# A change to a kernel

A Trainium2 kernel in raw Bass. Each change is traced through the code before it is run; then its result is given, and at the end why.

## The inputs

From the reference program:

~~~python
kernel_name = 'mk_perceiver_d1_seqx_r2_e166c1'
~~~

The reference program's inputs, by name, type and shape:

~~~text
x: float32 [4, 128, 512]
ctx_1024: float32 [4, 2048, 512]
L0_xattn_Wq: float32 [512, 512]
L0_xattn_bq: float32 [512]
L0_xattn_Wk: float32 [512, 512]
L0_xattn_bk: float32 [512]
L0_xattn_Wv: float32 [512, 512]
L0_xattn_bv: float32 [512]
L0_xattn_Wo: float32 [512, 512]
L0_xattn_bo: float32 [512]
L0_attn_w_qkv: float32 [1536, 512]
L0_attn_b_qkv: float32 [1536]
L0_ffn_Wr: float32 [512, 8]
L0_ffn_br: float32 [8]
L0_ffn_W1: float32 [8, 512, 1024]
L0_ffn_b1: float32 [8, 1024]
L0_ffn_W2: float32 [8, 1024, 512]
L0_ffn_b2: float32 [8, 512]
~~~

## The kernel

This version passes the check below. Parts that the changes do not touch are left out, as marked.

~~~python
import concourse.bass as bass
from concourse import mybir
from contextlib import ExitStack
F32 = mybir.dt.float32
F32R = mybir.dt.float32r
I32 = mybir.dt.int32
U32 = mybir.dt.uint32
ALU = mybir.AluOpType
ACT = mybir.ActivationFunctionType
AX = mybir.AxisListType.X
P = 128
NB, L, D = 4, 128, 512
S = 2048
H, DH = 16, 32
E, F = 8, 1024
C = D // P
G = 4
SB = 256
BLK = S // SB
TPB = SB // P
T = S // P
HALF = 64
J = F // P
SCALE = float(DH) ** -0.5
EPS = 1e-5
OVER = (NB * L - 1) // P
STEPS = E + OVER
def program(nc, x, ctx_t, wq, bq, wk, bk, wv, bv, wo, bo, wqkv_t, bqk, bv2, wr, br, w1, b1, w2, b2, out):
    es = ExitStack()
    with es:
        heads_d = nc.dram_tensor("local_heads", (NB, H, L, DH), F32, kind="Internal").ap()
        slots_x = nc.dram_tensor("slots_x", (STEPS * P, D), F32, kind="Internal").ap()
        slots_y = nc.dram_tensor("slots_y", (STEPS * P, D), F32, kind="Internal").ap()
        top = [-(-nc.sbuf_base // 32) * 32]
        at = {}
        def place(name, shape, dt, offset=None):
            size = 4
            for k in shape[1:]:
                size *= k
            if offset is None:
                offset = top[0]
                top[0] += -(-size // 32) * 32
            at[name] = offset
            return nc.alloc_sbuf_tensor_at(name, list(shape), dt, offset=offset)
# ... lines 45 to 64 left out
        x_sb = place("x_sb", [P, NB, D], F32)
# ... lines 66 to 77 left out
        before = place("before", [P, P], F32)
        ones = place("ones", [P, P], F32)
# ... lines 80 to 95 left out
        mean_all = place("mean_all", [P, NB], F32)
        rstd_all = place("rstd_all", [P, NB], F32)
        logits = place("logits", [P, NB, E], F32)
        assert top[0] <= nc.sbuf_usable_end, (top[0], nc.sbuf_usable_end)
        wkv_raw = place("wkv_raw", [P, 2, C, D], F32, at["e_sb"])
# ... lines 101 to 106 left out
        high = [at["w2_2"] + 4 * J * D]
        def over(name, shape, dt=F32):
            size = 4
            for k in shape[1:]:
                size *= k
            t = place(name, shape, dt, high[0])
            high[0] += -(-size // 32) * 32
            assert high[0] <= at["wo_sb"]
            return t
        b1_sb = [over(f"b1_{i}", [P, J]) for i in range(3)]
        b2_sb = [over(f"b2_{i}", [P, D]) for i in range(3)]
        xs = [over(f"xs_{i}", [P, D]) for i in range(3)]
        y_sb = [over(f"y_{i}", [P, D]) for i in range(2)]
        xs_t = over("xs_t", [P, C, P])
        h_sb = over("h_sb", [P, F])
        h_t = over("h_t", [P, J, P])
        xf = over("xf", [P, NB, D])
        yg = over("yg", [P, NB, D])
        oh = over("oh", [P, NB, E])
        oh_idx = over("oh_idx", [P, NB, E])
        iota_e = over("iota_e", [P, E])
        r_a = over("r_a", [P, NB, E])
        r_b = over("r_b", [P, NB, E])
        pref = over("pref", [P, 2, NB * E])
        base = over("base", [P, NB, E])
        cnt = over("cnt", [P, E])
        ov = over("ov", [P, 3, E])
        cum = over("cum", [P, 2, E])
        tok = over("tok", [P, 6, NB])
        slot_i = over("slot_i", [P, NB], I32)
        maxl = over("maxl", [P, NB])
        rp = over("rp", [P, NB])
        plan = over("plan", [P, 4])
        plan_i = over("plan_i", [P, 4], I32)
        def bank(name, shape):
            return es.enter_context(nc.psum_tensor(name, shape, F32))
        ps_proj = [bank(f"ps_proj{i}", [P, 512]) for i in range(2)]
        ps_s = [bank(f"ps_s{i}", [P, G, L]) for i in range(G)]
        ps_pv = bank("ps_pv", [P, G, L])
        ps_m = bank("ps_m", [P, 512])
        ps_m4 = ps_m[:, :].rearrange("p (g l) -> p g l", g=G)
        def sem(name):
            return es.enter_context(nc.semaphore(name))
        x0_in, x_in, wk_in, wv_in, wq_in, consts_in, late_in, wqkv_in, wo_in, bo_in = (sem(n) for n in (
            "x0_in", "x_in", "wk_in", "wv_in", "wq_in", "consts_in", "late_in", "wqkv_in", "wo_in", "bo_in"))
        ctx_in = [sem("ctx_in0"), sem("ctx_in1")]
        masks, consts_set = sem("masks"), sem("consts_set")
        zeroed, xs_zeroed = sem("zeroed"), sem("xs_zeroed")
        y_zeroed = sem("y_zeroed")
        dve_own, pool_own = sem("dve_own"), sem("pool_own")
        var_ready, rstd_ready, xn_ready, xt_done, xt_ready = (sem(n) for n in (
            "var_ready", "rstd_ready", "xn_ready", "xt_done", "xt_ready"))
        q_done, qf_ready, wkv_split, qd_ready, qd_zeroed = (sem(n) for n in (
            "q_done", "qf_ready", "wkv_split", "qd_ready", "qd_zeroed"))
        x_biased, kd_zeroed, p_zeroed, ot_done, ot_ready = (sem(n) for n in (
            "x_biased", "kd_zeroed", "p_zeroed", "ot_done", "ot_ready"))
        ctx_high = sem("ctx_high")
        pair_in = [sem("pair_in0"), sem("pair_in1")]
        ctx_split, k_done, v_done, k_ready, v_ready = (sem(n) for n in (
            "ctx_split", "k_done", "v_done", "k_ready", "v_ready"))
        s_done, max_done, exp_done, rz_ready, vs_ready, pv_done = (sem(n) for n in (
            "s_done", "max_done", "exp_done", "rz_ready", "vs_ready", "pv_done"))
        attn_ready, wo_done, x1n_ready, tr_done, tr_ready = (sem(n) for n in (
            "attn_ready", "wo_done", "x1n_ready", "tr_done", "tr_ready"))
        qkv2_done, qkv2_ready, s2_done, s2_read, s2_ready, p2_exp, p2_ready = (sem(n) for n in (
            "qkv2_done", "qkv2_ready", "s2_done", "s2_read", "s2_ready", "p2_exp", "p2_ready"))
        pt_done, pt_ready, o2_done, o2_read, heads_out, heads_in = (sem(n) for n in (
            "pt_done", "pt_ready", "o2_done", "o2_read", "heads_out", "heads_in"))
        lg_done, lg_taken, lg_ready = sem("lg_done"), sem("lg_taken"), sem("lg_ready")
        oh_ready, pref_done, plan_ready, xf_ready, scattered = (sem(n) for n in (
            "oh_ready", "pref_done", "plan_ready", "xf_ready", "scattered"))
        up_in = [sem("up_in0"), sem("up_in1")]
        down_in = [sem("down_in0"), sem("down_in1")]
        xs_in = [sem("xs_in0"), sem("xs_in1")]
        y_out = [sem("y_out0"), sem("y_out1")]
        xst_done, xst_ready, h_done, h_ready, ht_done, ht_ready, y_done, y_ready = (sem(n) for n in (
            "xst_done", "xst_ready", "h_done", "h_ready", "ht_done", "ht_ready", "y_done", "y_ready"))
        o_w_in, o_xs_in = sem("o_w_in"), sem("o_xs_in")
        gathered, out_ready, stored = sem("gathered"), sem("out_ready"), sem("stored")
        block = es.enter_context(nc.Block())
        DVE_CHAIN = 31
        def wait(eng, s, value):
            if not isinstance(value, int) or value > 0:
                eng.wait_ge(s, value)
        FIRST, AFTER = -TPB - 1, T - TPB - 1
        AT_WO, AT_X1, AT_Q, AT_K, AT_V, AT_S, AT_P, AT_O, AT_X2, AT_LG = 2, 3, 4, 5, 6, 7, 13, 21, 25, 25
        AT_SUM, AT_X2_IN = 12, 23
        AT_NORM = {2: 1, 8: 2, 14: 3}
        AT_BIAS = 20
        @block.sync
        def _(sp):
            sp.dma_start(x_sb[:, 0, :], x[0]).then_inc(x0_in, 16)
            sp.dma_start(wkv_raw[:, 0], wk.rearrange("(c p) n -> p c n", p=P)).then_inc(wk_in, 16)
            def load_ctx(n, b):
                wait(sp, v_done, n * T + TPB * (b - 1))
                sp.dma_start(ctx_raw[:, b % 2, :], ctx_t[n, b]).then_inc(ctx_in[b % 2], 16)
            def load_pairs(n, b, tiles=range(TPB)):
                for i in tiles:
                    if i:
                        wait(sp, s_done, n * T * G + (TPB * b + i - 1) * G)
                    else:
                        sp.wait_ge(k_ready, n * 2 * BLK + 2 * b + 2)
                    for pair in range(2):
# ... lines 210 to 213 left out
            def local_heads(n):
                sp.wait_ge(o2_read, n + 1)
                sp.dma_start(heads_d[n].rearrange("h t d -> t h d"),
                             o2[:, :].rearrange("t (h d) -> t h d", d=DH)).then_inc(heads_out, 16)
                sp.wait_ge(heads_out, n * 16 + 16)
                sp.dma_start(mixed[:, :], heads_d[n].rearrange("h t d -> (h t d)").rearrange("(p c) -> p c", c=D)
                             ).then_inc(heads_in, 16)
# ... lines 221 to 226 left out
            sp.dma_start(bv_row[:, :], bv.partition_broadcast(P)).then_inc(consts_in, 16)
            sp.dma_start(x_sb[:, 1:NB, :], x[1:NB].rearrange("n t d -> t n d")).then_inc(x_in, 16)
            load_pairs(0, 0)
            sp.dma_start(bo_row[:, :], bo.partition_broadcast(P)).then_inc(bo_in, 16)
# ... lines 231 to 257 left out
            def load_up(s, e, arrived):
                sp.dma_start(w1_sb[s][:, :, :], w1[e].rearrange("(c p) h -> p c h", p=P)).then_inc(arrived, 16)
                sp.dma_start(b1_sb[s][:, :], b1[e]).then_inc(arrived, 16)
            def load_down(s, e, arrived):
                sp.dma_start(w2_sb[s][:, :, :], w2[e].rearrange("(j p) d -> p j d", p=P)).then_inc(arrived, 16)
                sp.dma_start(b2_sb[s][:, :], b2[e].partition_broadcast(P)).then_inc(arrived, 16)
            def load_slots(s, i, arrived):
                sp.dma_start(xs[s][:, :], slots_x[i * P:(i + 1) * P, :] if isinstance(i, int)
                             else slots_x.rearrange("(i p) d -> i p d", p=P)[i]).then_inc(arrived, 16)
            sp.wait_ge(v_done, NB * T)
            sp.wait_ge(s_done, NB * T * G)
# ... lines 269 to 275 left out
            load_slots(1, 1, xs_in[1])
            sp.wait_ge(plan_ready, 1)
            n_over = sp.value_load(plan_i[0:1, OVER:OVER + 1], min_val=0, max_val=OVER)
            with sp.If(n_over > 0):
                e = sp.value_load(plan_i[0:1, 0:1], min_val=0, max_val=E - 1)
                load_up(2, e, o_w_in)
                load_down(2, e, o_w_in)
# ... lines 283 to 286 left out
                    sp.wait_ge(ht_ready, 4 * i + 2 * s - 2)
                    load_up(s, 2 * i + s, up_in[s])
                    load_slots(s, 2 * i + s, xs_in[s])
                    sp.wait_ge(y_ready, 2 * i + s - 1)
                    load_down(s, 2 * i + s, down_in[s])
            with sp.If(n_over > 1):
                with sp.Fori(1, n_over) as i:
                    sp.wait_ge(y_ready, i + E)
                    e = sp.value_load(plan_i[0:1, bass.ds(i, 1)], min_val=0, max_val=E - 1)
                    load_up(2, e, o_w_in)
                    load_down(2, e, o_w_in)
                    load_slots(2, i + E, o_xs_in)
            sp.wait_ge(out_ready, 1)
            sp.dma_start(out.rearrange("n t d -> t n d"), yg[:, :, :]).then_inc(stored, 16)
            sp.wait_ge(stored, 16)
        @block.gpsimd
        def _(pool):
            nc.gpsimd.memset(ident[:, :], 0.0).then_inc(pool_own, 1)
            nc.gpsimd.memset(ones[:, :], 1.0).then_inc(pool_own, 1)
            nc.gpsimd.memset(power[:, :], -0.5).then_inc(pool_own, 1)
            pool.wait_ge(pool_own, 3)
            nc.gpsimd.affine_select(out=ident[:, :], in_=ident[:, :], compare_op=ALU.not_equal, fill=1.0,
                                    base=0, pattern=[[-1, P]], channel_multiplier=1).then_inc(masks, 1)
            nc.gpsimd.affine_select(out=before[:, :], in_=ones[:, :], compare_op=ALU.is_gt, fill=0.0,
                                    base=0, pattern=[[1, P]], channel_multiplier=-1).then_inc(masks, 1)
            def inverse_root(k):
                pool.wait_ge(var_ready, k + 1)
                nc.gpsimd.tensor_tensor(out=rstd[:, :], in0=var_eps[:, :], in1=power[:, :], op=ALU.pow
                                        ).then_inc(rstd_ready, 1)
# ... lines 316 to 318 left out
            def split_low(n, b):
                wait(pool, ctx_high, n * BLK + b + 1)
                nc.gpsimd.tensor_tensor(out=ctx_lo[:, b % 2, :], in0=ctx_raw[:, b % 2, :],
                                        in1=ctx_hi[:, b % 2, :].bitcast(F32), op=ALU.subtract
                                        ).then_inc(ctx_split, 1)
            def scale_v(n, t):
                pool.wait_ge(v_ready, n * T + t + 1)
                pool.wait_ge(rz_ready, n * T + t + 1)
                wait(pool, pv_done, n * T + t - 1)
                nc.gpsimd.tensor_tensor(
                    out=v_scaled[:, t % 2, :].rearrange("p (h d) -> p h d", d=DH),
                    in0=v_raw[:, t % 4, :].rearrange("p (h d) -> p h d", d=DH),
                    in1=rz[:, t % 2, :].unsqueeze(2).to_broadcast([P, H, DH]), op=ALU.mult).then_inc(vs_ready, 1)
            def batch(n, first):
                if first < 0:
                    split_low(n, 0)
# ... lines 335 to 367 left out
            pool.wait_ge(y_zeroed, 16)
            pool.wait_ge(xf_ready, 1)
            for n in range(NB):
                nc.gpsimd.indirect_dma_start(
                    out=slots_x, out_offset=bass.IndirectOffsetOnAxis(ap=slot_i[:, n:n + 1].bitcast(U32), axis=0),
                    in_=xf[:, n, :], in_offset=None).then_inc(scattered, 16)
            with pool.Fori(0, E // 2) as i:
                for s in range(2):
                    pool.wait_ge(y_ready, 2 * i + s + 1)
                    pool.dma_start(ys[2 * i + s], y_sb[s][:, :]).then_inc(y_out[s], 16)
            for s in range(2):
                pool.wait_ge(y_out[s], 16 * (E // 2 + 1))
            n_over = pool.value_load(plan_i[0:1, OVER:OVER + 1], min_val=0, max_val=OVER)
            with pool.If(n_over > 0):
                with pool.Fori(0, n_over) as i:
                    pool.wait_ge(y_ready, i + E + 1)
                    pool.dma_start(ys[i + E], y_sb[0][:, :]).then_inc(y_out[0], 16)
                    pool.wait_ge(y_out[0], i * 16 + 16 + 16 * (E // 2 + 1))
            for n in range(NB):
                nc.gpsimd.indirect_dma_start(
                    out=yg[:, n, :], out_offset=None, in_=slots_y,
                    in_offset=bass.IndirectOffsetOnAxis(ap=slot_i[:, n:n + 1].bitcast(U32), axis=0)
                ).then_inc(gathered, 16)
        @block.scalar
        def _(act):
            def exps(n, t):
                wait(act, pv_done, n * T + t - 1)
                for g in range(G):
                    act.wait_ge(max_done, n * T * G + t * G + g + 1)
                    for k in range(G):
                        h = G * g + k
                        last = nc.scalar.activation(e_sb[:, t % 2, h * L:(h + 1) * L], ps_s[g][:, k, :], ACT.Exp,
                                                    bias=nmax[:, t % 2, h:h + 1], scale=1.0,
                                                    accum_out=zsum[:, t % 2, h:h + 1])
                    last.then_inc(exp_done, 1)
            def split_high(n, b):
                act.wait_ge(ctx_in[b % 2], (n * (BLK // 2) + b // 2) * 16 + 16)
                wait(act, v_done, n * T + TPB * (b - 1))
                nc.scalar.activation(ctx_hi[:, b % 2, :], ctx_raw[:, b % 2, :], ACT.Copy).then_inc(ctx_high, 1)
            def local_exp(n):
                act.wait_ge(s2_ready, n + 1)
                nc.scalar.activation(s2[:, :, :], s2[:, :, :], ACT.Exp, scale=SCALE).then_inc(p2_exp, 1)
            def batch(n, first):
                if first < 0:
                    split_high(n, 0)
                for t in range(first, AFTER):
                    exps(n, t)
                    if t % 2 == 0 and t // 2 + 2 < BLK:
                        split_high(n, t // 2 + 2)
                    if first < 0 and t == AT_SUM // 2 - 1:
                        local_exp(n - 1)
            split_high(0, 0)
            split_high(0, 1)
            batch(0, 0)
            with act.Fori(1, NB) as n:
                batch(n, FIRST)
            for t in range(AFTER, T):
                exps(NB - 1, t)
            local_exp(NB - 1)
            act.wait_ge(lg_ready, 1)
            nc.scalar.activation(r_b[:, :, :], r_a[:, :, :], ACT.Exp).then_inc(lg_ready, 1)
            def take_h(k):
                for half in range(2):
                    act.wait_ge(h_done, 2 * k + half + 1)
                    if half == 0:
                        wait(act, ht_done, 2 * k)
                    nc.scalar.activation(h_sb[:, half * 512:(half + 1) * 512],
                                         ps_s[half][:, :, :].rearrange("p g l -> p (g l)"), ACT.Copy
                                         ).then_inc(h_ready, 1)
            take_h(0)
            with act.Fori(1, E) as k:
                take_h(k)
            n_over = act.value_load(plan_i[0:1, OVER:OVER + 1], min_val=0, max_val=OVER)
            with act.If(n_over > 0):
                with act.Fori(0, n_over) as i:
                    take_h(i + E)
        @block.vector
        def _(dve):
            own = [0, 0]
            def link(ins):
                own[1] += 1
                ins.then_inc(dve_own, 1)
                dve.wait_ge(dve_own, own[0] + own[1])
            def norm(row, k, ready):
# ... lines 452 to 458 left out
                dve.wait_ge(rstd_ready, k + 1)
                nc.vector.tensor_scalar(xn[:, :], xn[:, :], rstd[:, :], None, ALU.mult).then_inc(ready, 1)
            def take_xt(n):
                dve.wait_ge(xt_done, n + 1)
                wait(dve, q_done, n)
                nc.vector.tensor_copy(xn_t[:, :, :], ps_m4).then_inc(xt_ready, 1)
            def take_q(n):
                dve.wait_ge(q_done, n + 1)
                for g in range(G):
                    last = nc.vector.tensor_scalar(qf[:, g, n * L:(n + 1) * L], ps_m4[:, g, :], bq_col[:, g:g + 1],
                                                   SCALE, ALU.add, ALU.mult)
                last.then_inc(qf_ready, 1)
# ... lines 471 to 479 left out
            def split_weights(i, arrived, hi, lo):
                dve.wait_ge(arrived, 16)
                link(nc.vector.tensor_copy(hi[:, :, :], wkv_raw[:, i]))
                nc.vector.tensor_tensor(lo[:, :, :], wkv_raw[:, i], hi[:, :, :].bitcast(F32), ALU.subtract
                                        ).then_inc(wkv_split, 1)
            def queries(n):
                wait(dve, s_done, n * T * G)
                dve.wait_ge(qd_zeroed, 2)
                dve.wait_ge(qf_ready, n + 1) if isinstance(n, int) else dve.wait_ge(qf_ready, NB)
                for k in range(G):
                    r = slice(DH * k, DH * (k + 1))
# ... lines 491 to 516 left out
            def take_v(n, t):
                dve.wait_ge(v_done, n * T + t + 1)
                wait(dve, vs_ready, n * T + t - 3)
                nc.vector.tensor_tensor(v_raw[:, t % 4, :], ps_proj[t % 2][:, :], bv_row[:, :], ALU.add
                                        ).then_inc(v_ready, 1)
            def maxima(n, t):
                for g in range(G):
                    dve.wait_ge(s_done, n * T * G + t * G + g + 1)
                    nc.vector.tensor_reduce(nmax[:, t % 2, G * g:G * (g + 1)], ps_s[g][:, :, :], AX, ALU.max,
                                            negate=True).then_inc(max_done, 1)
            def sums(n, t):
                dve.wait_ge(exp_done, n * T * G + (t + 1) * G)
                nc.vector.reciprocal(rz[:, t % 2, :], zsum[:, t % 2, :]).then_inc(rz_ready, 1)
            def take_attn(n):
                dve.wait_ge(xs_zeroed, 16 * STEPS)
                dve.wait_ge(y_zeroed, 16)
                dve.wait_ge(y_out[0], 16)
                dve.wait_ge(y_out[1], 16)
                dve.wait_ge(pv_done, n * T + T)
                nc.vector.tensor_copy(attn_t[:, :, :], ps_pv[:, :, :]).then_inc(attn_ready, 1)
            def local(n, place):
                row = cur[:, :]
                last_batch = isinstance(n, int)
                def in_bank(g):
                    return ps_s[g][:, :, :] if last_batch else ps_m4
# ... lines 542 to 587 left out
                def take_p(g):
                    dve.wait_ge(pt_done, n * G + g + 1)
                    nc.vector.tensor_copy(p_t_last[:, g] if last_batch else p_t[:, :, :], in_bank(g)
                                          ).then_inc(pt_ready, 1)
                def take_heads(g):
                    dve.wait_ge(o2_done, n * G + g + 1)
                    nc.vector.tensor_copy(attn_t[:, g, :], in_bank(g)[:, 0, :]).then_inc(ot_ready, 1)
# ... lines 595 to 616 left out
                if place == AT_LG:
                    dve.wait_ge(lg_done, n + 1)
                    nc.vector.tensor_tensor(logits[:, n, :], ps_m[:, 0:E], br_row[:, :], ALU.add).then_inc(lg_taken, 1)
            def batch(n, first):
                for t in range(first, AFTER):
                    b = t // 2 + 1
# ... lines 623 to 642 left out
            def chain(value, used):
                own[0], own[1] = value, used
            dve.wait_ge(x0_in, 16)
            norm(x_sb[:, 0, :], 0, xn_ready)
            split_weights(0, wk_in, wk_hi, wk_lo)
            take_xt(0)
# ... lines 649 to 658 left out
                chain((n - 1) * DVE_CHAIN + start, 0)
                batch(n, FIRST)
                assert own[1] == DVE_CHAIN, own
            chain(start + (NB - 1) * DVE_CHAIN, 0)
            for t in range(AFTER, T):
                maxima(NB - 1, t)
                sums(NB - 1, t - 1)
                if t == AFTER:
                    take_v(NB - 1, T - 2)
                    take_v(NB - 1, T - 1)
            sums(NB - 1, T - 1)
            take_attn(NB - 1)
            for place in range(2 * AFTER):
                local(NB - 1, place)
            dve.wait_ge(lg_taken, NB)
            link(nc.vector.tensor_reduce(maxl[:, :], logits[:, :, :], AX, ALU.max))
            wide = maxl[:, :].unsqueeze(2).to_broadcast([P, NB, E])
            nc.vector.tensor_tensor(r_a[:, :, :], logits[:, :, :], wide, ALU.subtract).then_inc(lg_ready, 1)
            link(nc.vector.tensor_tensor(oh[:, :, :], logits[:, :, :], wide, ALU.is_ge))
            for e in range(E):
                last = nc.vector.memset(iota_e[:, e:e + 1], float(e - E))
            link(last)
            iota_w = iota_e[:, :].unsqueeze(1).to_broadcast([P, NB, E])
            link(nc.vector.tensor_tensor(oh_idx[:, :, :], oh[:, :, :], iota_w, ALU.mult))
            link(nc.vector.tensor_reduce(maxl[:, :], oh_idx[:, :, :], AX, ALU.min))
            nc.vector.tensor_tensor(oh[:, :, :], iota_w, wide, ALU.is_equal).then_inc(oh_ready, 1)
            dve.wait_ge(lg_ready, 2)
            link(nc.vector.tensor_reduce(tok[:, 0, :], r_b[:, :, :], AX, ALU.add))
            link(nc.vector.reciprocal(rp[:, :], tok[:, 0, :]))
            dve.wait_ge(pref_done, 1)
            nc.vector.tensor_copy(pref[:, 0, :], ps_proj[0][:, 0:NB * E])
            link(nc.vector.tensor_copy(pref[:, 1, :], ps_proj[0][:, NB * E:2 * NB * E]))
            whole = pref[:, 1, :].rearrange("p (n e) -> p n e", e=E)
            link(nc.vector.memset(base[:, 0, :], 0.0))
            for n in range(1, NB):
                link(nc.vector.tensor_tensor(base[:, n, :], base[:, n - 1, :], whole[:, n - 1, :], ALU.add))
            link(nc.vector.tensor_tensor(cnt[:, :], base[:, NB - 1, :], whole[:, NB - 1, :], ALU.add))
            link(nc.vector.tensor_tensor(base[:, :, :], base[:, :, :],
                                         pref[:, 0, :].rearrange("p (n e) -> p n e", e=E), ALU.add))
            link(nc.vector.tensor_tensor(oh_idx[:, :, :], oh[:, :, :], base[:, :, :], ALU.mult))
            link(nc.vector.tensor_reduce(tok[:, 1, :], oh_idx[:, :, :], AX, ALU.add))
            for i in range(OVER):
                last = nc.vector.tensor_scalar(ov[:, i, :], cnt[:, :], float((i + 1) * P), None, ALU.is_gt)
            link(last)
            link(nc.vector.tensor_tensor(ov[:, 0, :], ov[:, 0, :], ov[:, 1, :], ALU.add))
            link(nc.vector.tensor_tensor(ov[:, 0, :], ov[:, 0, :], ov[:, 2, :], ALU.add))
            link(nc.vector.tensor_copy(cum[:, 0, 0:1], ov[:, 0, 0:1]))
            for e in range(1, E):
                link(nc.vector.tensor_tensor(cum[:, 0, e:e + 1], cum[:, 0, e - 1:e], ov[:, 0, e:e + 1], ALU.add))
            link(nc.vector.tensor_tensor(cum[:, 1, :], cum[:, 0, :], ov[:, 0, :], ALU.subtract))
            for i in range(OVER):
                link(nc.vector.tensor_scalar(ov[:, 1, :], cum[:, 0, :], float(i), None, ALU.is_le))
                link(nc.vector.tensor_reduce(plan[:, i:i + 1], ov[:, 1, :], AX, ALU.add))
            link(nc.vector.tensor_scalar(plan[:, 0:OVER], plan[:, 0:OVER], float(E - 1), None, ALU.min))
            link(nc.vector.tensor_copy(plan[:, OVER:OVER + 1], cum[:, 0, E - 1:E]))
            link(nc.vector.tensor_scalar(iota_e[:, :], iota_e[:, :], float(E), float(P), ALU.add, ALU.mult))
            link(nc.vector.tensor_tensor(oh_idx[:, :, :], oh[:, :, :], iota_w, ALU.mult))
            link(nc.vector.tensor_reduce(tok[:, 2, :], oh_idx[:, :, :], AX, ALU.add))
            link(nc.vector.tensor_tensor(oh_idx[:, :, :], oh[:, :, :],
                                         cum[:, 1, :].unsqueeze(1).to_broadcast([P, NB, E]), ALU.mult))
            link(nc.vector.tensor_reduce(tok[:, 3, :], oh_idx[:, :, :], AX, ALU.add))
            link(nc.vector.tensor_scalar(tok[:, 3, :], tok[:, 3, :], float(E - 1), float(P), ALU.add, ALU.mult))
            link(nc.vector.tensor_tensor(tok[:, 3, :], tok[:, 3, :], tok[:, 2, :], ALU.subtract))
            link(nc.vector.tensor_scalar(tok[:, 4, :], tok[:, 1, :], float(P), None, ALU.is_ge))
            link(nc.vector.tensor_tensor(tok[:, 3, :], tok[:, 3, :], tok[:, 4, :], ALU.mult))
            link(nc.vector.tensor_tensor(tok[:, 3, :], tok[:, 3, :], tok[:, 2, :], ALU.add))
            link(nc.vector.tensor_tensor(tok[:, 3, :], tok[:, 3, :], tok[:, 1, :], ALU.add))
            link(nc.vector.tensor_copy(slot_i[:, :], tok[:, 3, :]))
            nc.vector.tensor_copy(plan_i[:, :], plan[:, :]).then_inc(plan_ready, 1)
            for n in range(NB):
                last = nc.vector.tensor_scalar(xf[:, n, :], x_sb[:, n, :], mean_all[:, n:n + 1], rstd_all[:, n:n + 1],
                                               ALU.subtract, ALU.mult)
            last.then_inc(xf_ready, 1)
            def take_x(k):
                dve.wait_ge(xst_done, k + 1)
                nc.vector.tensor_copy(xs_t[:, :, :], ps_m4).then_inc(xst_ready, 1)
            def take_hidden(s, k, w, w_count):
                dve.wait_ge(w, w_count)
                for i in range(2):
                    dve.wait_ge(ht_done, 2 * k + i + 1)
                    for j in range(4 * i, 4 * i + 4):
                        last = nc.vector.tensor_scalar(h_t[:, j, :], ps_s[2 + i][:, j % 4, :], b1_sb[s][:, j:j + 1],
                                                       0.0, ALU.add, ALU.max)
                    last.then_inc(ht_ready, 1)
            def take_y(s, k, w, w_count, stores):
                dve.wait_ge(y_done, k + 1)
                dve.wait_ge(w, w_count)
                wait(dve, y_out[s % 2], stores)
                nc.vector.tensor_tensor(y_sb[s % 2][:, :], ps_pv[:, :, :].rearrange("p g l -> p (g l)"),
                                        b2_sb[s][:, :], ALU.add).then_inc(y_ready, 1)
            def step(s, k, i):
                take_x(k)
                if not isinstance(k, int) or k:
                    take_y(1 - s, k - 1, down_in[1 - s], (i + s) * 32, (i + s) * 16)
                take_hidden(s, k, up_in[s], i * 32 + 32)
            step(0, 0, 0)
            step(1, 1, 0)
            with dve.Fori(1, E // 2) as i:
                step(0, 2 * i, i)
                step(1, 2 * i + 1, i)
            take_y(1, E - 1, down_in[1], E // 2 * 32, E // 2 * 16)
            n_over = dve.value_load(plan_i[0:1, OVER:OVER + 1], min_val=0, max_val=OVER)
            with dve.If(n_over > 0):
                with dve.Fori(0, n_over) as i:
                    take_x(i + E)
                    take_hidden(2, i + E, o_w_in, i * 64 + 64)
                    take_y(2, i + E, o_w_in, i * 64 + 64, i * 16 + 16 * (E // 2 + 1))
            dve.wait_ge(gathered, 16 * NB)
            for n in range(NB):
                last = nc.vector.scalar_tensor_tensor(yg[:, n, :], yg[:, n, :], rp[:, n:n + 1], x_sb[:, n, :],
                                                      ALU.mult, ALU.add)
            last.then_inc(out_ready, 1)
        @block.tensor
        def _(pe):
            mm = nc.tensor.matmul
            pe.wait_ge(masks, 2)
            def transpose_xn(n):
                pe.wait_ge(xn_ready, n + 1)
                wait(pe, qf_ready, n)
                for c in range(C):
                    last = nc.tensor.transpose(ps_m4[:, c, :], xn[:, c * P:(c + 1) * P], ident[:, :])
                last.then_inc(xt_done, 1)
            def make_q(n):
                pe.wait_ge(xt_ready, n + 1)
                pe.wait_ge(wq_in, 16)
                for g in range(G):
                    for c in range(C):
                        last = mm(ps_m4[:, g, :], wq_sb[:, c, g * P:(g + 1) * P], xn_t[:, c, :], start=c == 0,
                                  stop=c == C - 1, skip_group_check=True)
                last.then_inc(q_done, 1)
            def prepare(place):
                if place - 2 in AT_NORM:
                    transpose_xn(AT_NORM[place - 2])
                if place - 3 in AT_NORM:
                    make_q(AT_NORM[place - 3])
# ... lines 794 to 808 left out
            def project_v(n, b):
                pe.wait_ge(wkv_split, 2)
                for i in range(TPB):
                    pe.wait_ge(k_ready, n * 2 * BLK + 2 * b + i + 1)
                    k = 0
                    for c in range(C):
                        rows = slice(c * SB + i * P, c * SB + (i + 1) * P)
                        for z, w in ((ctx_hi, wv_hi), (ctx_hi, wv_lo), (ctx_lo, wv_hi)):
                            last = mm(ps_proj[i][:, :], z[:, b % 2, rows], w[:, c, :], start=k == 0,
                                      stop=k == 3 * C - 1)
                            k += 1
                    last.then_inc(v_done, 1)
# ... lines 821 to 834 left out
            def weigh(n, t):
                pe.wait_ge(exp_done, n * T * G + (t + 1) * G)
                pe.wait_ge(vs_ready, n * T + t + 1)
                if t == 0:
                    wait(pe, attn_ready, n)
                for g in range(G):
                    for k in range(G):
                        h = G * g + k
                        last = mm(ps_pv[DH * k:DH * (k + 1), g, :], v_scaled[:, t % 2, h * DH:(h + 1) * DH],
                                  e_sb[:, t % 2, h * L:(h + 1) * L], start=t == 0 and g == 0, stop=t % T == T - 1,
                                  skip_group_check=True)
                last.then_inc(pv_done, 1)
            def local(n, place):
                last_batch = isinstance(n, int)
                def in_bank(g):
                    return ps_s[g][:, :, :] if last_batch else ps_m4
                if place == AT_WO:
                    pe.wait_ge(wo_in, 16)
                    pe.wait_ge(attn_ready, n + 1)
                    wait(pe, lg_taken, n)
                    for g in range(G):
                        last = mm(ps_m[:, :], attn_t[:, g, :], wo_sb[:, g, :], start=g == 0, stop=g == G - 1)
# ... lines 857 to 880 left out
                if AT_S <= place < AT_S + G:
# ... lines 882 to 884 left out
                    if g == 0:
                        pe.wait_ge(qkv2_ready, 3 * n + 3)
                    mm(in_bank(g).rearrange("p g l -> p (g l)"), q2t[:, g, :], kd[:, g, :], start=True, stop=True).then_inc(s2_done, 1)
                def transpose_p(g):
                    if g and not last_batch:
                        pe.wait_ge(ot_ready, n * G + g)
                    else:
                        pe.wait_ge(p2_ready, n + 1)
                    for k in range(G):
                        last = nc.tensor.transpose(in_bank(g)[:, k, :], p_pad[:, G * g + k, :], ident[:, :])
                    last.then_inc(pt_done, 1)
                def weigh_local(g):
                    pe.wait_ge(pt_ready, n * G + g + 1)
                    for k in range(G):
                        h = G * g + k
                        last = mm(in_bank(g)[DH * k:DH * (k + 1), 0, :], v2[:, h * DH:(h + 1) * DH],
                                  p_t_last[:, g, k, :] if last_batch else p_t[:, k, :], start=True, stop=True,
                                  skip_group_check=True)
                    last.then_inc(o2_done, 1)
# ... lines 904 to 916 left out
                if place == AT_LG:
# ... lines 918 to 920 left out
                    last.then_inc(lg_done, 1)
            def batch(n, first):
                for t in range(first, AFTER):
                    b = t // 2 + 1
                    scores(n, t)
                    if first < 0:
                        local(n - 1, 2 * t)
                    else:
                        prepare(2 * t)
                    project_v(n, b) if t % 2 else project_k(n, b)
                    if t or first:
                        weigh(n, t - 1)
                    if first < 0:
                        local(n - 1, 2 * t + 1)
                    else:
                        prepare(2 * t + 1)
            transpose_xn(0)
            project_k(0, 0)
            make_q(0)
            project_v(0, 0)
            batch(0, 0)
            with pe.Fori(1, NB) as n:
                batch(n, FIRST)
            for t in range(AFTER, T):
                scores(NB - 1, t)
                if t == AFTER:
                    project_v(NB - 1, BLK - 1)
                weigh(NB - 1, t - 1)
            weigh(NB - 1, T - 1)
            for place in range(2 * AFTER):
                local(NB - 1, place)
            pe.wait_ge(oh_ready, 1)
            flat = oh[:, :, :].rearrange("p n e -> p (n e)")
            mm(ps_proj[0][:, 0:NB * E], before[:, :], flat, start=True, stop=True, skip_group_check=True)
            mm(ps_proj[0][:, NB * E:2 * NB * E], ones[:, :], flat, start=True, stop=True, skip_group_check=True
               ).then_inc(pref_done, 1)
            def transpose_x(s, k, arrived, count):
                pe.wait_ge(arrived, count)
                wait(pe, xst_ready, k)
                for c in range(C):
                    last = nc.tensor.transpose(ps_m4[:, c, :], xs[s][:, c * P:(c + 1) * P], ident[:, :])
                last.then_inc(xst_done, 1)
            def up(s, k, arrived, count):
                pe.wait_ge(xst_ready, k + 1)
                pe.wait_ge(arrived, count)
                for half in range(2):
                    wait(pe, h_ready, 2 * k)
                    for c in range(C):
                        last = mm(ps_s[half][:, :, :].rearrange("p g l -> p (g l)"), xs_t[:, c, :],
                                  w1_sb[s][:, c, half * 512:(half + 1) * 512], start=c == 0, stop=c == C - 1)
                    last.then_inc(h_done, 1)
                for i in range(2):
# ... lines 973 to 976 left out
                    last.then_inc(ht_done, 1)
            def down(s, k, arrived, count):
                pe.wait_ge(arrived, count)
                wait(pe, y_ready, k)
                for j in range(J):
                    if j % 4 == 0:
                        pe.wait_ge(ht_ready, 2 * k + j // 4 + 1)
                    last = mm(ps_pv[:, :, :].rearrange("p g l -> p (g l)"), h_t[:, j, :], w2_sb[s][:, j, :],
                              start=j == 0, stop=j == J - 1)
                last.then_inc(y_done, 1)
            def step(s, k, i):
                transpose_x(s, k, xs_in[s], i * 16 + 16)
                if not isinstance(k, int) or k:
                    down(1 - s, k - 1, down_in[1 - s], (i + s) * 32)
                up(s, k, up_in[s], i * 32 + 32)
# ... lines 992 to 1003 left out
def kernel(x, ctx_1024, L0_xattn_Wq, L0_xattn_bq, L0_xattn_Wk, L0_xattn_bk, L0_xattn_Wv, L0_xattn_bv, L0_xattn_Wo,
# ... lines 1005 to 1022 left out
    for name, v in data.items():
        v = np.ascontiguousarray(v)
        arrays["in_" + name] = v
        args.append(nc.dram_tensor("in_" + name, v.shape, mybir.dt.from_np(v.dtype), kind="ExternalInput").ap())
    args.append(nc.dram_tensor("out_0", (NB, L, D), F32, kind="ExternalOutput").ap())
# ... lines 1028 to 1031 left out
~~~

## The check

Each version is built for the chip and then run in the instruction-level simulator with its race detector on. The run must end, and the outputs must be finite and agree with the reference within bounds. A version can fail by a data race, a semaphore race, a deadlock, NaN or inf, wrong values, a read of memory that it has not written, or a refusal by the build. The simulator fills memory that was never written with NaN and refuses most reads of bytes that still belong to an earlier tile.

## Change 1, to the kernel above

~~~diff
--- before.py
+++ after.py
@@ -122,17 +122,20 @@
         h_t = over("h_t", [P, J, P])
         xf = over("xf", [P, NB, D])
         yg = over("yg", [P, NB, D])
-        oh = over("oh", [P, NB, E])
+        oh = over("oh", [P, NB + 1, E])
         oh_idx = over("oh_idx", [P, NB, E])
         iota_e = over("iota_e", [P, E])
         r_a = over("r_a", [P, NB, E])
         r_b = over("r_b", [P, NB, E])
-        pref = over("pref", [P, 2, NB * E])
-        base = over("base", [P, NB, E])
-        cnt = over("cnt", [P, E])
-        ov = over("ov", [P, 3, E])
-        cum = over("cum", [P, 2, E])
-        tok = over("tok", [P, 6, NB])
+        over_cum = over("over_cum", [P, 2, E // 2 + E])
+        over_off = over("over_off", [P, E])
+        by_i = over("by_i", [P, OVER, E])
+        rank = over("rank", [P, NB])
+        chosen = over("chosen", [P, NB])
+        first_slot = over("first_slot", [P, NB])
+        beyond = over("beyond", [P, NB])
+        moved = over("moved", [P, NB])
+        esum = over("esum", [P, NB])
         slot_i = over("slot_i", [P, NB], I32)
         maxl = over("maxl", [P, NB])
         rp = over("rp", [P, NB])
@@ -182,7 +185,8 @@
         xst_done, xst_ready, h_done, h_ready, ht_done, ht_ready, y_done, y_ready = (sem(n) for n in (
             "xst_done", "xst_ready", "h_done", "h_ready", "ht_done", "ht_ready", "y_done", "y_ready"))
         o_w_in, o_xs_in = sem("o_w_in"), sem("o_xs_in")
-        gathered, out_ready, stored = sem("gathered"), sem("out_ready"), sem("stored")
+        gathered = [sem(f"gathered{n}") for n in range(NB)]
+        out_ready, stored = sem("out_ready"), sem("stored")
         block = es.enter_context(nc.Block())
         DVE_CHAIN = 31
         def wait(eng, s, value):
@@ -296,9 +300,10 @@
                     load_up(2, e, o_w_in)
                     load_down(2, e, o_w_in)
                     load_slots(2, i + E, o_xs_in)
-            sp.wait_ge(out_ready, 1)
-            sp.dma_start(out.rearrange("n t d -> t n d"), yg[:, :, :]).then_inc(stored, 16)
-            sp.wait_ge(stored, 16)
+            for n in range(NB):
+                sp.wait_ge(out_ready, n + 1)
+                sp.dma_start(out[n], yg[:, n, :]).then_inc(stored, 16)
+            sp.wait_ge(stored, NB * 16)
         @block.gpsimd
         def _(pool):
             nc.gpsimd.memset(ident[:, :], 0.0).then_inc(pool_own, 1)
@@ -387,7 +392,7 @@
                 nc.gpsimd.indirect_dma_start(
                     out=yg[:, n, :], out_offset=None, in_=slots_y,
                     in_offset=bass.IndirectOffsetOnAxis(ap=slot_i[:, n:n + 1].bitcast(U32), axis=0)
-                ).then_inc(gathered, 16)
+                ).then_inc(gathered[n], 16)
         @block.scalar
         def _(act):
             def exps(n, t):
@@ -668,67 +673,84 @@
                     take_v(NB - 1, T - 1)
             sums(NB - 1, T - 1)
             take_attn(NB - 1)
+            counts = ps_proj[0][:, 0:(NB + 1) * E].rearrange("p (n e) -> p n e", e=E)
+            some = NB - 1
+            idle = slice(0, some)
+            def wide(v, k):
+                return v.unsqueeze(2).to_broadcast([P, k, E])
+            def normed(n):
+                return nc.vector.tensor_scalar(xf[:, n, :], x_sb[:, n, :], mean_all[:, n:n + 1], rstd_all[:, n:n + 1],
+                                               ALU.subtract, ALU.mult)
+            def route_first():
+                nc.vector.memset(oh[:, some:, :], 0.0)
+                nc.vector.memset(over_cum[:, :, :], 0.0)
+                for e in range(E):
+                    last = nc.vector.memset(iota_e[:, e:e + 1], float(e - E))
+                link(last)
+                dve.wait_ge(lg_taken, some)
+                link(nc.vector.tensor_reduce(maxl[:, idle], logits[:, idle, :], AX, ALU.max))
+                nc.vector.tensor_tensor(r_a[:, idle, :], logits[:, idle, :], wide(maxl[:, idle], some), ALU.subtract)
+                link(nc.vector.tensor_tensor(oh[:, idle, :], logits[:, idle, :], wide(maxl[:, idle], some), ALU.is_ge))
+                iota_w = iota_e[:, :].unsqueeze(1).to_broadcast([P, some, E])
+                link(nc.vector.tensor_tensor(oh_idx[:, idle, :], oh[:, idle, :], iota_w, ALU.mult))
+                link(nc.vector.tensor_reduce(chosen[:, idle], oh_idx[:, idle, :], AX, ALU.min))
+                nc.vector.tensor_tensor(oh[:, idle, :], iota_w, wide(chosen[:, idle], some), ALU.is_equal
+                                        ).then_inc(oh_ready, 1)
+                for n in range(some):
+                    normed(n)
+                dve.wait_ge(pref_done, 1)
+                link(nc.vector.tensor_tensor(oh_idx[:, idle, :], oh[:, idle, :], counts[:, idle, :], ALU.mult))
+                link(nc.vector.tensor_reduce(rank[:, idle], oh_idx[:, idle, :], AX, ALU.add))
             for place in range(2 * AFTER):
+                if place == AT_X2_IN:
+                    route_first()
                 local(NB - 1, place)
             dve.wait_ge(lg_taken, NB)
-            link(nc.vector.tensor_reduce(maxl[:, :], logits[:, :, :], AX, ALU.max))
-            wide = maxl[:, :].unsqueeze(2).to_broadcast([P, NB, E])
-            nc.vector.tensor_tensor(r_a[:, :, :], logits[:, :, :], wide, ALU.subtract).then_inc(lg_ready, 1)
-            link(nc.vector.tensor_tensor(oh[:, :, :], logits[:, :, :], wide, ALU.is_ge))
-            for e in range(E):
-                last = nc.vector.memset(iota_e[:, e:e + 1], float(e - E))
+            mine = slice(some, NB)
+            link(nc.vector.tensor_reduce(maxl[:, mine], logits[:, some, :], AX, ALU.max))
+            link(nc.vector.scalar_tensor_tensor(oh_idx[:, some, :], logits[:, some, :], maxl[:, mine], iota_e[:, :],
+                                                ALU.is_ge, ALU.mult))
+            link(nc.vector.tensor_reduce(chosen[:, mine], oh_idx[:, some, :], AX, ALU.min))
+            nc.vector.tensor_scalar(oh[:, some, :], iota_e[:, :], chosen[:, mine], None, ALU.is_equal
+                                    ).then_inc(oh_ready, 1)
+            nc.vector.tensor_scalar(r_a[:, some, :], logits[:, some, :], maxl[:, mine], None, ALU.subtract
+                                    ).then_inc(lg_ready, 1)
+            nc.vector.tensor_scalar(first_slot[:, :], chosen[:, :], float(P), float(P * E), ALU.mult, ALU.add)
+            link(normed(some))
+            dve.wait_ge(pref_done, 2)
+            cum0, cum1, pad = over_cum[:, 0, :], over_cum[:, 1, :], E // 2
+            link(nc.vector.tensor_scalar(cum0[:, pad:], counts[:, NB, :], float(P), None, ALU.is_gt))
+            for i in range(1, OVER):
+                link(nc.vector.scalar_tensor_tensor(cum0[:, pad:], counts[:, NB, :], float((i + 1) * P),
+                                                    cum0[:, pad:], ALU.is_gt, ALU.add))
+            for k, (a, b) in enumerate(((cum0, cum1), (cum1, cum0), (cum0, cum1))):
+                reach = 1 << k
+                ins = nc.vector.tensor_tensor(b[:, pad:], a[:, pad:], a[:, pad - reach:pad - reach + E], ALU.add)
+                if k < 2:
+                    link(ins)
+            nc.vector.tensor_tensor(oh_idx[:, some, :], oh[:, some, :], counts[:, some, :], ALU.mult)
+            link(ins)
+            link(nc.vector.tensor_reduce(rank[:, mine], oh_idx[:, some, :], AX, ALU.add))
+            link(nc.vector.scalar_tensor_tensor(over_off[:, :], cum1[:, pad - 1:pad - 1 + E], -1.0, iota_e[:, :],
+                                                ALU.add, ALU.subtract))
+            nc.vector.tensor_tensor(first_slot[:, :], first_slot[:, :], rank[:, :], ALU.add)
+            nc.vector.tensor_scalar(beyond[:, :], rank[:, :], float(P), None, ALU.is_ge)
+            link(nc.vector.tensor_tensor(oh_idx[:, :, :], oh[:, 0:NB, :],
+                                         over_off[:, :].unsqueeze(1).to_broadcast([P, NB, E]), ALU.mult))
+            link(nc.vector.tensor_reduce(moved[:, :], oh_idx[:, :, :], AX, ALU.add))
+            link(nc.vector.scalar_tensor_tensor(moved[:, :], moved[:, :], float(P), beyond[:, :], ALU.mult, ALU.mult))
+            link(nc.vector.tensor_tensor(moved[:, :], moved[:, :], first_slot[:, :], ALU.add))
+            nc.vector.tensor_copy(slot_i[:, :], moved[:, :]).then_inc(xf_ready, 1)
+            for i in range(OVER):
+                last = nc.vector.tensor_scalar(by_i[:, i, :], cum1[:, pad:], float(i), None, ALU.is_le)
             link(last)
-            iota_w = iota_e[:, :].unsqueeze(1).to_broadcast([P, NB, E])
-            link(nc.vector.tensor_tensor(oh_idx[:, :, :], oh[:, :, :], iota_w, ALU.mult))
-            link(nc.vector.tensor_reduce(maxl[:, :], oh_idx[:, :, :], AX, ALU.min))
-            nc.vector.tensor_tensor(oh[:, :, :], iota_w, wide, ALU.is_equal).then_inc(oh_ready, 1)
+            link(nc.vector.tensor_reduce(plan[:, 0:OVER], by_i[:, :, :], AX, ALU.add))
+            nc.vector.tensor_copy(plan[:, OVER:OVER + 1], cum1[:, pad + E - 1:pad + E])
+            link(nc.vector.tensor_scalar(plan[:, 0:OVER], plan[:, 0:OVER], float(E - 1), None, ALU.min))
+            nc.vector.tensor_copy(plan_i[:, :], plan[:, :]).then_inc(plan_ready, 1)
             dve.wait_ge(lg_ready, 2)
-            link(nc.vector.tensor_reduce(tok[:, 0, :], r_b[:, :, :], AX, ALU.add))
-            link(nc.vector.reciprocal(rp[:, :], tok[:, 0, :]))
-            dve.wait_ge(pref_done, 1)
-            nc.vector.tensor_copy(pref[:, 0, :], ps_proj[0][:, 0:NB * E])
-            link(nc.vector.tensor_copy(pref[:, 1, :], ps_proj[0][:, NB * E:2 * NB * E]))
-            whole = pref[:, 1, :].rearrange("p (n e) -> p n e", e=E)
-            link(nc.vector.memset(base[:, 0, :], 0.0))
-            for n in range(1, NB):
-                link(nc.vector.tensor_tensor(base[:, n, :], base[:, n - 1, :], whole[:, n - 1, :], ALU.add))
-            link(nc.vector.tensor_tensor(cnt[:, :], base[:, NB - 1, :], whole[:, NB - 1, :], ALU.add))
-            link(nc.vector.tensor_tensor(base[:, :, :], base[:, :, :],
-                                         pref[:, 0, :].rearrange("p (n e) -> p n e", e=E), ALU.add))
-            link(nc.vector.tensor_tensor(oh_idx[:, :, :], oh[:, :, :], base[:, :, :], ALU.mult))
-            link(nc.vector.tensor_reduce(tok[:, 1, :], oh_idx[:, :, :], AX, ALU.add))
-            for i in range(OVER):
-                last = nc.vector.tensor_scalar(ov[:, i, :], cnt[:, :], float((i + 1) * P), None, ALU.is_gt)
-            link(last)
-            link(nc.vector.tensor_tensor(ov[:, 0, :], ov[:, 0, :], ov[:, 1, :], ALU.add))
-            link(nc.vector.tensor_tensor(ov[:, 0, :], ov[:, 0, :], ov[:, 2, :], ALU.add))
-            link(nc.vector.tensor_copy(cum[:, 0, 0:1], ov[:, 0, 0:1]))
-            for e in range(1, E):
-                link(nc.vector.tensor_tensor(cum[:, 0, e:e + 1], cum[:, 0, e - 1:e], ov[:, 0, e:e + 1], ALU.add))
-            link(nc.vector.tensor_tensor(cum[:, 1, :], cum[:, 0, :], ov[:, 0, :], ALU.subtract))
-            for i in range(OVER):
-                link(nc.vector.tensor_scalar(ov[:, 1, :], cum[:, 0, :], float(i), None, ALU.is_le))
-                link(nc.vector.tensor_reduce(plan[:, i:i + 1], ov[:, 1, :], AX, ALU.add))
-            link(nc.vector.tensor_scalar(plan[:, 0:OVER], plan[:, 0:OVER], float(E - 1), None, ALU.min))
-            link(nc.vector.tensor_copy(plan[:, OVER:OVER + 1], cum[:, 0, E - 1:E]))
-            link(nc.vector.tensor_scalar(iota_e[:, :], iota_e[:, :], float(E), float(P), ALU.add, ALU.mult))
-            link(nc.vector.tensor_tensor(oh_idx[:, :, :], oh[:, :, :], iota_w, ALU.mult))
-            link(nc.vector.tensor_reduce(tok[:, 2, :], oh_idx[:, :, :], AX, ALU.add))
-            link(nc.vector.tensor_tensor(oh_idx[:, :, :], oh[:, :, :],
-                                         cum[:, 1, :].unsqueeze(1).to_broadcast([P, NB, E]), ALU.mult))
-            link(nc.vector.tensor_reduce(tok[:, 3, :], oh_idx[:, :, :], AX, ALU.add))
-            link(nc.vector.tensor_scalar(tok[:, 3, :], tok[:, 3, :], float(E - 1), float(P), ALU.add, ALU.mult))
-            link(nc.vector.tensor_tensor(tok[:, 3, :], tok[:, 3, :], tok[:, 2, :], ALU.subtract))
-            link(nc.vector.tensor_scalar(tok[:, 4, :], tok[:, 1, :], float(P), None, ALU.is_ge))
-            link(nc.vector.tensor_tensor(tok[:, 3, :], tok[:, 3, :], tok[:, 4, :], ALU.mult))
-            link(nc.vector.tensor_tensor(tok[:, 3, :], tok[:, 3, :], tok[:, 2, :], ALU.add))
-            link(nc.vector.tensor_tensor(tok[:, 3, :], tok[:, 3, :], tok[:, 1, :], ALU.add))
-            link(nc.vector.tensor_copy(slot_i[:, :], tok[:, 3, :]))
-            nc.vector.tensor_copy(plan_i[:, :], plan[:, :]).then_inc(plan_ready, 1)
-            for n in range(NB):
-                last = nc.vector.tensor_scalar(xf[:, n, :], x_sb[:, n, :], mean_all[:, n:n + 1], rstd_all[:, n:n + 1],
-                                               ALU.subtract, ALU.mult)
-            last.then_inc(xf_ready, 1)
+            link(nc.vector.tensor_reduce(esum[:, :], r_b[:, :, :], AX, ALU.add))
+            nc.vector.reciprocal(rp[:, :], esum[:, :])
             def take_x(k):
                 dve.wait_ge(xst_done, k + 1)
                 nc.vector.tensor_copy(xs_t[:, :, :], ps_m4).then_inc(xst_ready, 1)
@@ -763,11 +785,10 @@
                     take_x(i + E)
                     take_hidden(2, i + E, o_w_in, i * 64 + 64)
                     take_y(2, i + E, o_w_in, i * 64 + 64, i * 16 + 16 * (E // 2 + 1))
-            dve.wait_ge(gathered, 16 * NB)
             for n in range(NB):
-                last = nc.vector.scalar_tensor_tensor(yg[:, n, :], yg[:, n, :], rp[:, n:n + 1], x_sb[:, n, :],
-                                                      ALU.mult, ALU.add)
-            last.then_inc(out_ready, 1)
+                dve.wait_ge(gathered[n], 16)
+                nc.vector.scalar_tensor_tensor(yg[:, n, :], yg[:, n, :], rp[:, n:n + 1], x_sb[:, n, :],
+                                               ALU.mult, ALU.add).then_inc(out_ready, 1)
         @block.tensor
         def _(pe):
             mm = nc.tensor.matmul
@@ -947,13 +968,24 @@
                     project_v(NB - 1, BLK - 1)
                 weigh(NB - 1, t - 1)
             weigh(NB - 1, T - 1)
+            def count(left, n, first, last, start=False):
+                return mm(ps_proj[0][:, first * E:last * E], left[:, :],
+                          oh[:, n, :].unsqueeze(1).to_broadcast([P, last - first, E]) if n is not None
+                          else oh[:, :, :].rearrange("p n e -> p (n e)"),
+                          start=start, stop=True, skip_group_check=True)
+            def route_first():
+                pe.wait_ge(oh_ready, 1)
+                count(before, None, 0, NB + 1, start=True)
+                for n in range(NB - 1):
+                    last = count(ones, n, n + 1, NB + 1)
+                last.then_inc(pref_done, 1)
             for place in range(2 * AFTER):
+                if place == AT_X2_IN:
+                    route_first()
                 local(NB - 1, place)
-            pe.wait_ge(oh_ready, 1)
-            flat = oh[:, :, :].rearrange("p n e -> p (n e)")
-            mm(ps_proj[0][:, 0:NB * E], before[:, :], flat, start=True, stop=True, skip_group_check=True)
-            mm(ps_proj[0][:, NB * E:2 * NB * E], ones[:, :], flat, start=True, stop=True, skip_group_check=True
-               ).then_inc(pref_done, 1)
+            pe.wait_ge(oh_ready, 2)
+            count(before, NB - 1, NB - 1, NB)
+            count(ones, NB - 1, NB, NB + 1).then_inc(pref_done, 1)
             def transpose_x(s, k, arrived, count):
                 pe.wait_ge(arrived, count)
                 wait(pe, xst_ready, k)
~~~

### Trace

1. Hunks in order.
 - SBUF `over` area: `oh` grows to NB+1 rows. `pref`, `base`, `cnt`, `ov`, `cum`, `tok` go; `over_cum`, `over_off`, `by_i` and six [P, NB] tiles come.
 - `gathered` becomes four semaphores.
 - SP: the output leaves in four DMAs, each behind `out_ready` n+1.
 - Pool: gather n increments `gathered[n]`.
 - Vector: `route_first` runs before place 23 of the last batch and handles rows 0..2. The rest is rewritten over `counts`, a view of `ps_proj[0]` columns 0:40; `xf_ready` moves to the `slot_i` copy, ahead of `plan_ready`.
 - Vector end: each batch row waits on its own gather.
 - Tensor: `count` and `route_first`; matmuls accumulate in `ps_proj[0]`, with a second part after the places.

2. Space. The removed tiles take 256+128+32+96+64+96 = 672 bytes. The added ones take 96+32+96 plus six padded to 32, which is 416, and `oh` adds 32. The area shrinks, so `assert high[0] <= at["wo_sb"]` still holds.

3. Can `route_first` hang? Vector first waits `lg_taken` >= 3. Rows 0, 1 and 2 increment it at place AT_LG inside the `Fori(1, NB)` trips, which precede the last batch. Then Vector raises `oh_ready` to 1, and Tensor at place 23 answers with `pref_done` 1. A cycle would need Tensor at a place up to 22 to wait on Vector at 23 or later. The middle of `local` is left out on both sides, so this is not settled line by line, but no printed wait shows such an edge.

4. Early writes. `xf`, `oh`, `r_a` and others are now written at place 23 instead of after `lg_taken` NB. What lies below them in the overlay is in left-out lines 45 to 64. Nothing printed shows local's buffers there, and no verdict rests on it.

5. PSUM accumulation. The first `count(before, None, 0, 5, start=True)` clears the bank's bits and sets columns 0:40. Then `ones` with n=0 adds to columns 8:40, n=1 to 16:40, and n=2 to 24:40. Row 3 and row 4 of `oh` are zero from the memset, so columns 24:40 hold the totals of rows 0..2. The second part adds `before` for row 3 into 24:32 and `ones` for row 3 into 32:40. The Trainium skill's PSUM page says a matmul without `first_mm` adds where the bit is set. The printed matmuls between places 23 and 25 do not target `ps_proj[0]`, so the sums are right.

6. Bank order. Vector reads `counts` only after `pref_done` 1, and that product is linked before `oh_ready` goes to 2. Tensor waits `oh_ready` 2 before writing again. Vector rewrites `oh[:, some, :]` only after `pref_done` 1, and Tensor's matmuls complete in order, so its earlier read is finished. No collision here.

7. Row 3 after the places: `maxl[:, mine]` is linked, `oh_idx[:, some]` is linked, `chosen[:, mine]` is linked, then `oh` goes out with `oh_ready`. The `r_a` writes of both parts precede `lg_ready`; ScalarE waits for 1. `first_slot` reads `chosen`, which is linked. `normed(some)` is linked, so it covers the ones before it.

8. The scan. `cum0[:, pad:]` is linked after each of its three writes. Trip k=0: cum0 to cum1, reach 1, linked. k=1: cum1 to cum0, reach 2, linked. k=2: cum0 to cum1, reach 4, reads from column 0 (zero pad), and is not linked because of `if k < 2`. `ins` still names this k=2 instruction.

9. The next lines are:
 `nc.vector.tensor_tensor(oh_idx[:, some, :], oh[:, some, :], counts[:, some, :], ALU.mult)`
 `link(ins)`
 `link(nc.vector.tensor_reduce(rank[:, mine], oh_idx[:, some, :], AX, ALU.add))`
 Does `link(ins)` wait for the product? The product's return value is not assigned. `link` does `ins.then_inc(dve_own, 1)` on the k=2 add, which precedes the product, then waits for `own[0] + own[1]`. That count is met when the add completes, with the product possibly still in flight. The product increments nothing.

10. The reduce then reads `oh_idx[:, some, :]`, the very bytes the product writes, as the next Vector instruction; only a sequencer wait lies between. The skill's Vector page states that the pipeline drain does not make a same-engine read after write safe and that a semaphore or an intervening Vector op removed the measured stale reads. Neither covers the product here. Could another wait cover it? The earlier ones, `pref_done` 2 and the links of the scan, all precede the product, so no. Elsewhere in the section `first_slot` is an unlinked write that is followed by a later linked instruction, `normed(some)`, before its reader. Here the linked instruction is an earlier one. This is an unordered write and read of SBUF on every schedule. Stale content would be row 3 of the earlier product `(logits >= max) * iota`, giving a wrong `rank`.

11. The neighbours. `cum1` is covered by `link(ins)` for `over_off`. `beyond` and the sum into `first_slot` read `rank` after its link. `beyond` and `first_slot` are followed by the linked `oh_idx` product before use.

12. Slot arithmetic: `first_slot` = (e-8)*128 + 1024 + rank = e*128 + rank. `moved` adds (excl - 1 - e + 8)*128 beyond rank 128, giving (excl + 7)*128 + rank, as in the old formula.

13. `xf_ready` before `plan_i`: Pool, ScalarE and Tensor reach `plan_i` through `y_ready`, `h_done` or the like, which follow Vector's later increments; SP waits `plan_ready`. `rp` is unlinked, but its reader waits on `gathered[n]`, downstream of later `y_ready` increments. The stores wait `out_ready` n+1 and the end waits 64. All closed.

14. Weighing: the new matmuls with a broadcast moving operand and the overlay are possible but unshown faults. The misplaced `link(ins)` is certain: the `oh_idx` product and the reduce that reads it have no ordering. The forecast is that the race detector reports `oh_idx` on the Vector engine before any value is compared.

Verdict before the run: it fails with a data race (chance of passing: 5 in 100).

### Result

The version failed with a data race.

~~~text
RaceCondition: Single-core race (core 0)
READ(oh_idx_131) without proper synchronization with prior op WRITE(oh_idx_131) which is DVE instruction #983, but this READ is only synchronized with DVE instructions through #982.
Prior Instruction I-3317 : DVE TensorTensor out=[dt.float32@oh_idx_131_set+24:[[32, 128], [1, 8]]] in=[dt.float32@oh_130_set+24:[[40, 128], [1, 8]], dt.float32@ps_proj0_set+24:[[512, 128], [1, 8]]] op=AluOpType.mult 
Current Instruction I-3319 : DVE TensorReduce wait:S[dve_own]>=159 out=[dt.float32@rank_138_set+3:[[4, 128], [1, 1]]] in=[dt.float32@oh_idx_131_set+24:[[32, 128], [1, 8]]] op=AluOpType.add axis=AxisListType.X  update:S[dve_own]++1
~~~

## Trying a fix

Steps 9 and 10 found it: DVE #983 (I-3317) writes `oh_idx`, I-3319 reads it, and `dve_own>=159` covers only through #982, the k=2 add. The increment belongs on the product; completion there covers that add too. No other printed reader shows this slip.

~~~diff
--- before.py
+++ after.py
@@ -729,6 +729,5 @@
                 if k < 2:
                     link(ins)
-            nc.vector.tensor_tensor(oh_idx[:, some, :], oh[:, some, :], counts[:, some, :], ALU.mult)
-            link(ins)
+            link(nc.vector.tensor_tensor(oh_idx[:, some, :], oh[:, some, :], counts[:, some, :], ALU.mult))
             link(nc.vector.tensor_reduce(rank[:, mine], oh_idx[:, some, :], AX, ALU.add))
             link(nc.vector.scalar_tensor_tensor(over_off[:, :], cum1[:, pad - 1:pad - 1 + E], -1.0, iota_e[:, :],
~~~

The product now raises `dve_own` to 159, so the reduce waits for its bytes, and the earlier k=2 add is complete before `over_off` reads `cum1`. The number of links is unchanged, so every later count stays. The remaining risk is a second fault after I-3319, in the expert loop, the split gathers or the values, or in the left-out lines. The slot arithmetic and the waits recount cleanly, so passing is likely. Chance of passing: 88 in 100.

The patched version passed the check.

The run confirms that the link on the product orders the reduce and that no later fault stops this check; the patched version was not run on a chip. The patch cures the fault. The count of links is the same, no part of the change is given up, and the k = 2 add still completes before `over_off` reads `cum1`, now through the increments of later linked instructions. The accumulation in `ps_proj[0]` and the four gathers passed unaltered.

## Why change 1 failed

The deciding rule comes from the Trainium skill's Vector page: the drain does not make a same-engine read after write safe. In its measurements under the default ordering mode, a semaphore or one intervening Vector op removed the stale read, and the failing version had neither for the product. Before the change, the product of `oh` and `base` was itself wrapped in `link(...)`, directly ahead of the reduce into `tok[:, 1, :]`.

On a chip the skill page reports stale reads for this pattern, so a wrong `rank` for row 3 and wrong slots are possible there (not run).

The trace in hindsight. The forecast was right. Steps 8 to 10 decided it, and they hold.

Step 12 holds too: for a rank of 128 or more both formulas give the slot "(excl + 7)*128 + rank".

Step 3 rested on left-out parts of `local`, and step 4 on the left-out overlay. The patched version passes with these and the accumulation of step 5 unchanged, which settles those doubts for the simulator only.

To carry over. When a chain helper attaches its increment to a saved instruction, check that the saved name is the writer that the next instruction reads, or a later compute instruction of that engine. In Vector code a completion wait on an earlier instruction does not cover a later, unlinked write.
